# A change to a kernel

A Trainium2 kernel in raw Bass. Each change is traced through the code before it is run; then its result is given, and at the end why.

## The inputs

From the reference program:

~~~python
kernel_name = 'mk_perceiver_d4_seqx_r4_8d9d63'
~~~

The reference program's inputs, by name, type and shape:

~~~text
x: float32 [16, 64, 256]
ctx_1024: float32 [16, 1601, 256]
mask_Bx1x1xS2_fk0: float32 [16, 1, 1, 1601]
mask_BxS2_ik0: int32 [16, 1601]
L0_xattn_Wq: float32 [256, 256]
L0_xattn_bq: float32 [256]
L0_xattn_Wk: float32 [256, 256]
L0_xattn_bk: float32 [256]
L0_xattn_Wv: float32 [256, 256]
L0_xattn_bv: float32 [256]
L0_xattn_Wo: float32 [256, 256]
L0_xattn_bo: float32 [256]
L0_attn_qkv_w: float32 [768, 256]
L0_attn_proj_w: float32 [256, 256]
L0_attn_proj_b: float32 [256]
L0_attn_slopes: float32 [16]
L0_ffn_gate_w: float32 [64, 256]
L0_ffn_gate_bias: float32 [64]
L0_ffn_Wg: float32 [64, 176, 256]
L0_ffn_Wu: float32 [64, 176, 256]
L0_ffn_Wd: float32 [64, 256, 176]
L0_ffn_Sg: float32 [352, 256]
L0_ffn_Su: float32 [352, 256]
L0_ffn_Sd: float32 [256, 352]
L1_xattn_Wq: float32 [256, 256]
L1_xattn_bq: float32 [256]
L1_xattn_Wk: float32 [256, 256]
L1_xattn_bk: float32 [256]
L1_xattn_Wv: float32 [256, 256]
L1_xattn_bv: float32 [256]
L1_xattn_Wo: float32 [256, 256]
L1_xattn_bo: float32 [256]
L1_attn_Wq: float32 [256, 1024]
L1_attn_Wk: float32 [256, 1024]
L1_attn_Wv: float32 [256, 1024]
L1_attn_Wo: float32 [1024, 256]
L1_ffn_fast_b: float32 [16, 16]
L1_ffn_w_fc: float32 [1024, 256]
L1_ffn_w_proj: float32 [256, 1024]
L1_ffn_u: float32 [1024, 16]
L1_ffn_v: float32 [16, 256]
L1_ffn_gate: float32 []
L2_xattn_Wq: float32 [256, 256]
L2_xattn_bq: float32 [256]
L2_xattn_Wk: float32 [256, 256]
L2_xattn_bk: float32 [256]
L2_xattn_Wv: float32 [256, 256]
L2_xattn_bv: float32 [256]
L2_xattn_Wh: float32 [256, 256]
L2_xattn_bh: float32 [256]
L2_attn_lower_bound: float32 [256]
L2_attn_W_in: float32 [256, 768]
L2_attn_b_in: float32 [768]
L2_attn_W_out: float32 [256, 256]
L2_attn_b_out: float32 [256]
L2_attn_gamma: float32 [256]
L2_attn_beta: float32 [256]
L2_ffn_router_w: float32 [256, 14]
L2_ffn_w1: float32 [14, 256, 512]
L2_ffn_b1: float32 [14, 512]
L2_ffn_w2: float32 [14, 512, 256]
L2_ffn_b2: float32 [14, 256]
L3_xattn_Wq: float32 [256, 256]
L3_xattn_bq: float32 [256]
L3_xattn_Wk: float32 [256, 256]
L3_xattn_bk: float32 [256]
L3_xattn_Wv: float32 [256, 256]
L3_xattn_bv: float32 [256]
L3_xattn_Wo: float32 [256, 256]
L3_xattn_bo: float32 [256]
L3_attn_Wq: float32 [256, 256]
L3_attn_bq: float32 [256]
L3_attn_Wk: float32 [256, 256]
L3_attn_bk: float32 [256]
L3_attn_Wv: float32 [256, 256]
L3_attn_bv: float32 [256]
L3_ffn_W1: float32 [1024, 256]
L3_ffn_b1: float32 [1024]
L3_ffn_W2: float32 [256, 1024]
L3_ffn_b2: float32 [256]
L3_ffn_scale: float32 []
~~~

## The kernel

This version passes the check below. Parts that the changes do not touch are left out, as marked.

~~~python
from collections import namedtuple
from contextlib import ExitStack, contextmanager
import numpy as np
import concourse.bass as bass
from concourse import mybir
F32 = mybir.dt.float32
I32 = mybir.dt.int32
F32R = mybir.dt.float32r
ALU = mybir.AluOpType
ACT = mybir.ActivationFunctionType
AX = mybir.AxisListType
P = 128
B, S, D = 16, 64, 256
TOK = B * S
TILES = TOK // P
KC = D // P
HALF = 512
CTX = 1601
# ... lines 19 to 28 left out
        block = mem.enter_context(nc.Block())
# ... lines 30 to 34 left out
class Net:
    def __init__(self, nc, dram, ctx):
# ... lines 37 to 54 left out
        self.ps = [whole[i // 2][:, (i % 2) * 1024:(i % 2) * 1024 + 1024] for i in range(4)]
# ... lines 56 to 74 left out
    def bank(self, i):
        return self.ps[i // 2][:, (i % 2) * 512:(i % 2) * 512 + 512]
# ... lines 77 to 80 left out
        def _(sp):
            sp.dma_start(net.x[:], d["x"].rearrange("(t p) n -> p t n", p=P)).then_inc(loaded, 16)
            sp.dma_start(net.ident[:], d["ident"]).then_inc(loaded, 16)
            sp.dma_start(net.stack2[:], d["stack2"]).then_inc(loaded, 16)
            sp.dma_start(net.parity[:], d["parity"]).then_inc(loaded, 16)
            sp.wait_ge(loaded, 64)
        @block.vector
        def _(dve):
            nc.vector.memset(net.eps[:], EPS).then_inc(eps_set, 1)
            nc.vector.memset(net.ones[:], 1.0).then_inc(eps_set, 1)
            dve.wait_ge(eps_set, 2)
# ... lines 92 to 102 left out
        def _(sp):
            sp.dma_start(gb[:, 0:KC], d[gamma]).then_inc(cols, 16)
            sp.dma_start(gb[:, KC:2 * KC], d[beta]).then_inc(cols, 16)
            net.load_next(sp, *ahead)
        @block.vector
        def _(dve):
            for t in range(TILES):
                nc.vector.bn_stats(stats[:, t, :], src[:, t, :]).then_inc(chain, 1)
            for t in range(TILES):
                dve.wait_ge(chain, t + 1)
                nc.vector.bn_aggr(mv[:, t, :], stats[:, t, :]).then_inc(stats_ready, 1)
            dve.wait_ge(std_ready, 1)
            nc.vector.reciprocal(rstd[:], std[:]).then_inc(chain, 1)
            dve.wait_ge(chain, TILES + 1)
            for t in range(TILES):
                nc.vector.tensor_scalar(xn[:, t, :], src[:, t, :], mv[:, t, 0:1], rstd[:, t:t + 1],
                                        ALU.subtract, ALU.mult).then_inc(xn_ready, 1)
        @block.scalar
        def _(act):
            act.wait_ge(stats_ready, TILES)
            nc.scalar.activation(std[:], mv[:, :, 1], ACT.Sqrt, bias=net.eps[:, 0:1]).then_inc(std_ready, 1)
            act.wait_ge(cols, 32)
            for t in range(TILES):
                act.wait_ge(turned, t + 1)
                for c in range(KC):
                    last = nc.scalar.activation(net.xnT[:, c, t * P:(t + 1) * P], net.bank(t % 8)[:, c * P:(c + 1) * P],
                                                ACT.Identity, scale=gb[:, c:c + 1], bias=gb[:, KC + c:KC + c + 1])
                last.then_inc(taken, 1)
        @block.tensor
        def _(pe):
            for t in range(TILES):
                pe.wait_ge(xn_ready, t + 1)
                for c in range(KC):
                    last = nc.tensor.transpose(net.bank(t % 8)[:, c * P:(c + 1) * P],
                                               xn[:, t, c * P:(c + 1) * P], net.ident[:])
                last.then_inc(turned, 1)
Add = namedtuple("Add", "w bias chunks src w_sb ahead", defaults=(KC, None, None, True))
Query = namedtuple("Query", "w bias wk mask m_rows")
def refresh(net, tag, add=None, query=None, xn=None):
# ... lines 142 to 170 left out
            def _(sp):
                sp.dma_start(wq[:], d[query.w].rearrange("(c p) n -> p c n", p=P)).then_inc(wq_in, 16)
                sp.dma_start(col[:], d[query.bias]).then_inc(wq_in, 16)
                if mask:
                    sp.dma_start(m[:].bitcast(I32) if mask == "mask_int" else m[:], d[mask]).then_inc(mask_in, 16)
                net.load_keys(sp, query.wk)
                if mask:
                    sp.wait_ge(m_high, 1)
                    sp.wait_ge(m_low, 1)
                    sp.dma_start(query.m_rows[:, 0:2], m_parts[:].bitcast(F32)).then_inc(stored, 16)
                    sp.dma_start(query.m_rows[:, 2], m[:]).then_inc(stored, 16)
                    sp.wait_ge(stored, 32)
        if add and add.bias:
            @block.gpsimd
            def _(pool):
                pool.wait_ge(net.next_in, net.next_count)
                for t in range(TILES):
                    nc.gpsimd.tensor_tensor(net.x[:, t, :], net.x[:, t, :], net.next_b[:], ALU.add).then_inc(biased, 1)
# ... lines 189 to 283 left out
def cross_attention(net, tag, wk, bk, wv, bv, qT, m_rows, ahead):
# ... lines 285 to 299 left out
    with ExitStack() as mem, stage(nc, names) as (
# ... lines 301 to 309 left out
        raw = net.sb(tag + "_raw", [P, CTX], ctx=mem)
# ... lines 311 to 332 left out
        def staged(b, k):
            if k == 0:
                return even_raw
            return raw[:] if b else first_raw
# ... lines 337 to 399 left out
        def _(pool):
            if masked:
                nc.gpsimd.memset(side[:].bitcast(F32), 1.0).then_inc(side_set, 1)
            for u in range(2):
                nc.gpsimd.memset(v[:, u].rearrange("p t (h w) -> p (t h) w", w=WINDOW)[:, :, 16:32], 1.0).then_inc(sums_set, 1)
            pool.wait_ge(low_done, 2)
            for b in range(1, B):
                for k in range(KC):
                    pool.wait_ge(high_done, 2 * b + k + 1)
                    nc.gpsimd.tensor_tensor(cl[:, b % 2, k, 0:CTX], staged(b, k), ch[:, b % 2, k, 0:CTX],
                                            ALU.subtract).then_inc(low_done, 1)
        @block.tensor
        def _(pe):
# ... lines 413 to 465 left out
            def weigh(k):
                half, part = (k // 2 - 1) // 2, (k // 2 - 1) % 2
                u, c, bank = half // KC % 2, half % KC, sets[k % 2][0]
                lo, hi = PARTS[part]
# ... lines 470 to 478 left out
            def project_v(k):
# ... lines 480 to 484 left out
                for t in range(lo, hi):
                    w = P if t < KEY_TILES - 1 else LAST_KEYS
                    for c in range(KC):
                        for m, (x, y) in enumerate(((ch, wh), (cl, wh), (ch, wl))):
# ... lines 489 to 491 left out
            def project_k(k):
# ... lines 493 to 498 left out
                for i in range(KC):
                    for n, (w, x) in enumerate(((wh, ch), (wl, ch), (wh, cl))):
# ... lines 501 to 538 left out
        def _(dve):
# ... lines 540 to 564 left out
            def take_weighed(k):
                n = k // 2 - 1
                half, part = n // 2, n % 2
# ... lines 568 to 570 left out
                if part == 0:
# ... lines 572 to 638 left out
            for n, k in enumerate((1, 0)):
# ... lines 640 to 692 left out
            rotary_computed(net, tag, chunks, wts, (qT, kT))
        else:
            rotary_moved(net, tag, chunks, wts, (qT, kT))
        attend_pairs(net, tag, width, chunks, wts[-1], extra_bias, qT, kT, ahead)
def rotary_computed(net, tag, chunks, wts, outs):
    nc, d = net.nc, net.dram
    UNITS = [(t, c, h) for t in range(2) for c in range(chunks) for h in range(2)]
    with ExitStack() as mem, stage(nc, "wq_in wk_in tab_in full taken rotated") as (
            block, wq_in, wk_in, tab_in, full, taken, rotated):
        w = net.sb(tag + "_w", [P, 4, KC, chunks * P], ctx=mem)
        tabs = net.sb(tag + "_rope", [P, 2, S], ctx=mem)
        part = net.sb(tag + "_part", [P, 2, 2, HALF], ctx=mem)
        @block.sync
        def _(sp):
            for n in range(4):
                sp.dma_start(w[:, n], d[wts[n]].rearrange("(c p) n -> p c n", p=P)).then_inc((wq_in, wk_in)[n // 2], 16)
            sp.dma_start(tabs[:], d[tag + "_rope"]).then_inc(tab_in, 16)
        @block.tensor
        def _(pe):
            for n, (t, c, h) in enumerate(UNITS):
                if c == h == 0:
                    pe.wait_ge((wq_in, wk_in)[t], 32)
                if n >= 4:
                    pe.wait_ge(taken, 2 * (n - 3))
                for r in range(2):
                    for k in range(KC):
                        last = nc.tensor.matmul(net.bank(2 * (n % 4) + r), w[:, 2 * t + r, k, c * P:(c + 1) * P],
                                                net.xnT[:, k, h * HALF:(h + 1) * HALF], start=(k == 0), stop=(k == KC - 1))
                last.then_inc(full, 1)
        @block.vector
        def _(dve):
            dve.wait_ge(tab_in, 16)
            for n, (t, c, h) in enumerate(UNITS):
                dve.wait_ge(full, n + 1)
                if n >= 2:
                    dve.wait_ge(rotated, n - 1)
                for r in range(2):
                    nc.vector.tensor_tensor(part[:, n % 2, r].rearrange("p (b s) -> p b s", s=S),
                                            net.bank(2 * (n % 4) + r).rearrange("p (b s) -> p b s", s=S),
                                            spread(tabs[:, r:r + 1], (P, B // 2, S)), ALU.mult).then_inc(taken, 1)
        @block.gpsimd
        def _(pool):
            for n, (t, c, h) in enumerate(UNITS):
                pool.wait_ge(taken, 2 * n + 2)
                nc.gpsimd.tensor_tensor(outs[t][:, c, h * HALF:(h + 1) * HALF], part[:, n % 2, 0], part[:, n % 2, 1],
                                        ALU.add).then_inc(rotated, 1)
def rotary_moved(net, tag, chunks, wts, outs):
    nc, d = net.nc, net.dram
    UNITS = [(t, c) for t in range(2) for c in range(chunks)]
    HALF_HEAD = 32
    BLOCKS = P // HALF_HEAD
    RING = 3
    names = "wq_in wk_in tab_in full raw_ready multiplied turned_done rotated " + " ".join(f"swapped{r}" for r in range(RING))
    with ExitStack() as mem, stage(nc, names) as (
            block, wq_in, wk_in, tab_in, full, raw_ready, multiplied, turned_done, rotated, *swapped):
        w = net.sb(tag + "_w", [P, 2, KC, chunks * P], ctx=mem)
        tabs = net.sb(tag + "_rope", [P, 2, S], ctx=mem)
        raw = net.sb(tag + "_raw", [P, RING, TOK], ctx=mem)
        swap = net.sb(tag + "_swap", [P, RING, TOK], ctx=mem)
        part = net.sb(tag + "_part", [P, RING, 2, TOK], ctx=mem)
        def by_batch(a):
            return a.rearrange("p (b s) -> p b s", s=S)
        def table(r):
            return spread(tabs[:, r:r + 1], (P, B, S))
        @block.sync
        def _(sp):
            for t in range(2):
                sp.dma_start(w[:, t], d[wts[t]].rearrange("(c p) n -> p c n", p=P)).then_inc((wq_in, wk_in)[t], 16)
            sp.dma_start(tabs[:], d[tag + "_rope"]).then_inc(tab_in, 16)
            for n in range(len(UNITS)):
                u = n % RING
                sp.wait_ge(raw_ready, n + 1)
                if n >= RING:
                    sp.wait_ge(turned_done, n - RING + 1)
                for k in range(BLOCKS):
                    to, of = k * HALF_HEAD, (k ^ 1) * HALF_HEAD
                    sp.dma_start(swap[to:to + HALF_HEAD, u], raw[of:of + HALF_HEAD, u]).then_inc(swapped[u], 16)
        @block.tensor
        def _(pe):
            for n, (t, c) in enumerate(UNITS):
# ... lines 773 to 779 stand in the diff
                                                net.xnT[:, k, h * HALF:(h + 1) * HALF], start=(k == 0), stop=(k == KC - 1))
                last.then_inc(full, 1)
        @block.scalar
        def _(act):
            for n in range(len(UNITS)):
# ... lines 785 to 814 stand in the diff
    F = BLOCKS * width
    N = B // 2
    names = ("w_in tab_in masked bias_ready v_full v_ready s_full biased maxed soft p_ready turned pt_ready o_full added "
             "inverted o_ready back_turned done")
    with ExitStack() as mem, stage(nc, names) as (
            block, w_in, tab_in, masked, bias_ready, v_full, v_ready, s_full, biased, maxed, soft, p_ready, turned, pt_ready,
            o_full, added, inverted, o_ready, back_turned, done):
        w = net.qT[:].rearrange("p c n -> p (c n)")[:, 0:2 * KC * F].rearrange("p (o c n) -> p o c n", o=2, c=KC)
        v = net.sb(tag + "_v", [P, B, F], ctx=mem)
        dist = net.sb(tag + "_dist", [P, S], ctx=mem)
        sc = net.sb(tag + "_s", [P, 2, HEADS, S], ctx=mem)
        mx = net.sb(tag + "_mx", [P, HEADS], ctx=mem)
        sums = net.sb(tag + "_sum", [P, HEADS], ctx=mem)
        rs = net.sb(tag + "_rs", [P, 2, HEADS], ctx=mem)
        pT = net.sb(tag + "_pT", [P, BLOCKS, P], ctx=mem)
        o = net.sb(tag + "_o", [P, 2, BLOCKS, width], ctx=mem)
        x_ps = net.ps[2]
        o_ps = net.ps[3].rearrange("p (o n) -> p o n", o=2)[:, :, 0:F]
        if extra_bias == "alibi":
            slopes = net.sb(tag + "_slopes", [P, HEADS], ctx=mem)
            bias = net.sb(tag + "_bias", [P, HEADS, S], ctx=mem)
            qm = net.sb(tag + "_qm", [P, 2, chunks, TOK], ctx=mem)
            s_ps = net.quads[0][:, :, 0:4 * S].rearrange("p j (h s) -> p j h s", s=S)
        else:
            s_ps = net.ps[0].rearrange("p (j h s) -> p j h s", j=2, s=S)
        def place(h):
            if extra_bias == "alibi":
                return h % 8 // 2, h // 8 * 2 + h % 2
            return h % 2, h // 2
        def per_head(a):
            return spread(a.unsqueeze(2), (P, HEADS, S))
        @block.sync
        def _(sp):
            for half in range(2):
                sp.dma_start(w[:, half], d[wv][half].rearrange("(c p) n -> p c n", p=P)).then_inc(w_in, 16)
            sp.dma_start(dist[:], d[tag + "_dist"]).then_inc(tab_in, 16)
            if extra_bias == "alibi":
                sp.dma_start(slopes[:], spread(d["slopes"], (P, HEADS))).then_inc(tab_in, 16)
            net.load_next(sp, *ahead)
        @block.tensor
        def _(pe):
            def scores(n):
                if n:
                    pe.wait_ge(biased, n)
                elif extra_bias == "alibi":
                    pe.wait_ge(masked, 2)
                for h in range(HEADS):
                    j, at = place(h)
                    for e in range(2):
                        tok = slice((2 * n + e) * S, (2 * n + e + 1) * S)
                        if extra_bias == "alibi":
                            r = slice(32 * j, 32 * j + 32)
                            left, right = qm[r, h % 2, h // 8, tok], kT[r, h // 8, tok]
                        else:
                            r = slice(64 * j, 64 * j + 64)
                            left, right = qT[r, at, tok], kT[r, at, tok]
                        last = nc.tensor.matmul(s_ps[e * S:(e + 1) * S, j, at], left, right, start=True, stop=True)
                last.then_inc(s_full, 1)
            def values(b):
                for half in range(2):
                    for k in range(KC):
                        last = nc.tensor.matmul(net.bank(b % 8)[half * S:(half + 1) * S, 0:F], net.xnT[:, k, b * S:(b + 1) * S],
                                                w[:, half, k], start=(k == 0), stop=(k == KC - 1))
                last.then_inc(v_full, 1)
            def turn(n):
                pe.wait_ge(p_ready, n + 1)
                if n >= 2:
                    pe.wait_ge(done, n - 1)
                flat = sc[:, n % 2].rearrange("p h s -> p (h s)")
                for i in range(BLOCKS):
                    last = nc.tensor.transpose(x_ps[:, i * P:(i + 1) * P], flat[:, i * P:(i + 1) * P], net.ident[:])
                last.then_inc(turned, 1)
            def attend(n):
                pe.wait_ge(pt_ready, n + 1)
                pe.wait_ge(v_ready, 2 * n + 2)
                if n:
                    pe.wait_ge(o_ready, n)
                for i in range(BLOCKS):
                    for e in range(2):
                        for half in range(2):
# ... lines 895 to 923 left out
        def _(dve):
            def shift_scores(n):
# ... lines 926 to 933 left out
                else:
                    nc.vector.scalar_tensor_tensor(sc[:, u], net.ps[0].rearrange("p (h s) -> p h s", s=S), 0.125,
# ... lines 936 to 991 left out
def causal_attention(net, tag):
# ... lines 993 to 995 left out
    with ExitStack() as mem, stage(nc, names) as (
# ... lines 997 to 1012 left out
        outs = [net.bank(t % 4)[:, 0:D] for t in range(TILES)]
        @block.sync
        def _(sp):
            sp.dma_start(w[:, 1], d["L3_attn_Wk"].rearrange("(c p) n -> p c n", p=P)).then_inc(wk_in, 16)
            sp.dma_start(w[:, 0], d["L3_attn_Wq"].rearrange("(c p) n -> p c n", p=P)).then_inc(wq_in, 16)
            sp.dma_start(cols[:, 0], d["L3_attn_bq"]).then_inc(bias_in, 16)
            sp.dma_start(cols[:, 1], d["L3_attn_bk"]).then_inc(bias_in, 16)
            sp.dma_start(w[:, 2], d["L3_attn_Wv"].rearrange("(c p) n -> p c n", p=P)).then_inc(wv_in, 16)
            sp.dma_start(bvb[:], spread(d["L3_attn_bv"], (P, D))).then_inc(bias_in, 16)
            sp.dma_start(mask[:], d["causal"]).then_inc(bias_in, 16)
        @block.tensor
        def _(pe):
            def project(h):
                tok = slice(h * HALF, (h + 1) * HALF)
                for i, n in enumerate((1, 0)):
# ... lines 1028 to 1057 left out
            def attend(t):
# ... lines 1059 to 1064 left out
                nc.tensor.matmul(outs[t], pT[:, t], v[:, t], start=True, stop=True).then_inc(o_full, 1)
# ... lines 1066 to 1084 left out
        def _(dve):
# ... lines 1086 to 1097 left out
            def add(t):
                dve.wait_ge(o_full, t + 1)
                dve.wait_ge(inverted, t + 1)
                nc.vector.scalar_tensor_tensor(net.x[:, t], outs[t], total[:, 1, t:t + 1], net.x[:, t], ALU.mult,
# ... lines 1102 to 1119 left out
        def _(act):
            def take(h):
                for i, n in enumerate((1, 0)):
# ... lines 1123 to 1167 left out
        def _(sp):
            sp.dma_start(w[:], d["gate_wT"].rearrange("(c p) n -> p c n", p=P)).then_inc(w_in, 16)
            sp.dma_start(gb[:], spread(d["gate_bias"], (P, E))).then_inc(w_in, 16)
            sp.dma_start(tri[:], spread(d["tri8"].unsqueeze(0), (P, G, G))).then_inc(w_in, 16)
        @block.tensor
        def _(pe):
            pe.wait_ge(w_in, 48)
            for t in range(TILES):
                for k in range(KC):
                    last = nc.tensor.matmul(net.bank(0)[:, t * E:(t + 1) * E], net.xnT[:, k, t * P:(t + 1) * P], w[:, k],
                                            start=(k == 0), stop=(k == KC - 1))
            last.then_inc(logits, 1)
        @block.scalar
        def _(act):
            act.wait_ge(logits, 1)
            nc.scalar.activation(score[:].rearrange("p t e -> p (t e)"), net.bank(0), ACT.Sigmoid).then_inc(sig, 1)
# ... lines 1184 to 1218 left out
def routed_experts(net, tag, xn, score, mask, x_rows, y_rows):
# ... lines 1220 to 1226 left out
    SHARED = 2 * TILES
    UNITS = SHARED + ROUTED_TILES
# ... lines 1229 to 1232 left out
    with ExitStack() as mem, stage(nc, names) as (
# ... lines 1234 to 1239 left out
        before = net.sb(tag + "_before", [P, P], ctx=mem)
# ... lines 1241 to 1274 left out
        table = net.bank(0)[:, 0:P]
# ... lines 1276 to 1326 left out
        def _(pe):
# ... lines 1328 to 1368 left out
            def index(t):
                pe.wait_ge(ones_made, 2 * t + 2)
                for k in range(K):
                    last = nc.tensor.matmul(table, of_row[:, t % 2, k], of_tile[:, t % 2, k], start=(t == k == 0),
# ... lines 1373 to 1381 left out
            for n in range(-3, UNITS):
                if SHARED <= n + 3 < UNITS:
                    turn(n + 3)
                if 0 <= n + 2 < UNITS:
# ... lines 1386 to 1388 left out
                if 0 <= n + 1 < UNITS:
# ... lines 1390 to 1393 left out
        def _(dve):
# ... lines 1395 to 1441 left out
            def index():
                dve.wait_ge(ones_used, TILES)
                link(nc.vector.scalar_tensor_tensor(spare[:], table, 0.0, pair[:, PAIRED + P:], ALU.is_equal, ALU.mult))
                link(nc.vector.scalar_tensor_tensor(to_pair[:], table, -1.0, spare[:], ALU.add, ALU.add))
# ... lines 1446 to 1473 left out
            for n in range(-3, UNITS):
                if SHARED <= n + 3 < UNITS:
# ... lines 1476 to 1480 left out
                if 0 <= n + 2 < UNITS:
# ... lines 1482 to 1498 left out
        def _(act):
# ... lines 1500 to 1509 left out
            for n in range(-3, UNITS):
                if 0 <= n + 2 < UNITS:
                    silu(n + 2)
                if 0 <= n + 1 < UNITS:
# ... lines 1514 to 1529 left out
        before = net.sb(tag + "_before", [P, P], ctx=mem)
# ... lines 1531 to 1584 left out
        def _(pool):
            nc.gpsimd.memset(zero[:], 0.0).then_inc(zero_set, 1)
            pool.wait_ge(cleared, 16)
            pool.wait_ge(slots_known, 1)
            for t in range(TILES):
                pool.indirect_dma_start(x_rows, bass.IndirectOffsetOnAxis(ap=slot_i[:, t:t + 1], axis=0), xn[:, t, :],
                                        None).then_inc(scattered, 16)
            pool.wait_ge(stored, 16 * TOP1_TILES)
            for t in range(TILES):
                pool.indirect_dma_start(yt[:, t, :], None, y_rows,
                                        bass.IndirectOffsetOnAxis(ap=slot_i[:, t:t + 1], axis=0)).then_inc(back[t], 16)
# ... lines 1596 to 1719 left out
def ternary_hidden(net, tag, wprT):
# ... lines 1721 to 1726 left out
    with ExitStack() as mem, stage(nc, names) as (
# ... lines 1728 to 1742 left out
        def part(n, h):
# ... lines 1744 to 1746 left out
        def _(sp):
            for n, name in enumerate(("L1_ffn_w_fc", "L1_ffn_w_proj")):
                rows = d[name].rearrange("(t p) n -> p t n", p=P)
                for h in range(2):
                    sp.dma_start(w[n][:, part(n, h)], rows[:, part(n, h)]).then_inc(w_in[n][h], 16)
                if n == 0:
                    sp.dma_start(v[:], d["L1_ffn_v"]).then_inc(rank_in, 16)
                    sp.dma_start(fbT[:], d["L1_ffn_fbT"]).then_inc(rank_in, 16)
                    sp.dma_start(uT[:], d["L1_ffn_uT"]).then_inc(rank_in, 16)
                    sp.dma_start(gate[:], spread(d["L1_ffn_gate"], (R, 1))).then_inc(rank_in, 16)
        @block.vector
        def _(dve):
# ... lines 1759 to 1763 left out
            def rounded(n, h):
                s = part(n, h)
# ... lines 1766 to 1775 left out
            for h in range(2):
                rounded(0, h)
                qh = q[0][:, part(0, h)]
                nc.vector.tensor_tensor(qh, qh, w[0][:, part(0, h)], ALU.add).then_inc(fc_rounded, 1)
# ... lines 1780 to 1887 left out
        def _(sp):
            w_rows = d["L2_attn_W_in"].rearrange("(c p) n -> p c n", p=P)
            sp.dma_start(w[:, :, 4 * P:], w_rows[:, :, 4 * P:]).then_inc(w_in, 16)
            sp.dma_start(bcols[:], d["L2_attn_b_in"]).then_inc(tables_in, 16)
            sp.dma_start(lb[:], d["L2_attn_lb"]).then_inc(tables_in, 16)
            sp.wait_ge(w_in, 16)
            sp.dma_start(w[:, :, 0:4 * P], w_rows[:, :, 0:4 * P]).then_inc(w_in, 16)
# ... lines 1895 to 1913 left out
        def _(act):
            act.wait_ge(tables_in, 32)
            for n in range(12):
                c, tok = FORGET_FIRST[n // 2], slice((n % 2) * HALF, (n % 2 + 1) * HALF)
                act.wait_ge(made, n + 1)
                nc.scalar.activation(net.actT[:, c, tok], net.bank(n % 8), ACT.Silu if c < 2 else ACT.Sigmoid,
                                     bias=bcols[:, c:c + 1]).then_inc(taken, 1)
            for t in range(TILES):
                act.wait_ge(turned, t + 1)
                nc.scalar.activation(y[:, t, :], net.bank(t)[:, 0:D], ACT.Copy).then_inc(y_taken, 1)
# ... lines 1924 to 1965 left out
        def _(pool):
            pool.wait_ge(u_ready, 4)
            nc.gpsimd.tensor_copy(half_at(rev, 1, B - 1), half_at(u, 1, B - 1)).then_inc(pool_step, 1)
            for n in range(1, B):
                m = B - 1 - n
                pool.wait_ge(pool_step, n)
                nc.gpsimd.tensor_tensor(ptmp[:], half_lam_at(1, m), half_at(rev, 1, m + 1), ALU.mult).then_inc(pool_mul, 1)
                pool.wait_ge(pool_mul, n)
                nc.gpsimd.tensor_tensor(half_at(rev, 1, m), ptmp[:], half_at(u, 1, m), ALU.add).then_inc(pool_step, 1)
def lora_ffn(net, tag, out):
# ... lines 1976 to 1978 left out
    with ExitStack() as mem, stage(nc, names) as (
# ... lines 1980 to 2018 left out
        def _(pool):
            nc.gpsimd.memset(pick_e2[:], 0.0).then_inc(cleared, 1)
            nc.gpsimd.memset(pick_g[:], 0.0).then_inc(cleared, 1)
            pool.wait_ge(bias_in, 16)
            for t in range(TILES):
                nc.gpsimd.tensor_tensor(net.x[:, t, :], net.x[:, t, :], b2[:], ALU.add).then_inc(biased, 1)
        @block.vector
        def _(dve):
# ... lines 2027 to 2046 left out
            for n, (pick, first, picked) in enumerate(((pick_e2, 9, e2_picked), (pick_g, 10, g_picked))):
# ... lines 2048 to 2146 left out
        def _(act):
            act.wait_ge(table_in, 80)
            for h in range(2):
                for c in range(8):
                    act.wait_ge(made, 8 * h + c + 1)
                    nc.scalar.activation(net.actT[:, c, h * HALF:(h + 1) * HALF], hidden_bank(h, c // 4, c % 4), ACT.Gelu,
                                         bias=b1[:, c:c + 1]).then_inc(taken, 1)
# ... lines 2154 to 2160 left out
        def _(sp):
            for t in range(TILES):
                sp.wait_ge(taken, t + 1)
                for e in range(2):
                    sp.dma_start(scratch[2 * t + e].rearrange("h s f -> s h f"),
                                 a[e * S:(e + 1) * S, t, :].rearrange("p (h f) -> p h f", f=16)).then_inc(stored, 16)
            sp.wait_ge(stored, 32 * TILES)
            flat = scratch.rearrange("b h s f -> (b h s f)").rearrange("(t p n) -> p t n", p=P, n=D)
            sp.dma_start(r[:], flat).then_inc(loaded, 16)
        @block.tensor
        def _(pe):
            for t in range(TILES):
                for c in range(KC):
                    last = nc.tensor.transpose(net.bank(t)[:, c * P:(c + 1) * P], net.actT[:, c, t * P:(t + 1) * P],
                                               net.ident[:])
                last.then_inc(turned, 1)
            pe.wait_ge(loaded, 16)
            pe.wait_ge(taken, TILES)
            for t in range(TILES):
                for c in range(KC):
                    last = nc.tensor.transpose(net.bank(t)[:, c * P:(c + 1) * P], r[:, t, c * P:(c + 1) * P], net.ident[:])
                last.then_inc(turned_back, 1)
        @block.scalar
        def _(act):
            for t in range(TILES):
                act.wait_ge(turned, t + 1)
                nc.scalar.activation(a[:, t, :], net.bank(t)[:, 0:D], ACT.Copy).then_inc(taken, 1)
            for t in range(TILES):
                act.wait_ge(turned_back, t + 1)
                nc.scalar.activation(net.actT[:, 0:KC, t * P:(t + 1) * P],
                                     net.bank(t)[:, 0:D].rearrange("p (c n) -> p c n", c=KC), ACT.Copy).then_inc(taken_back, 1)
def program(nc, dram, out, only=None):
    with ExitStack() as ctx:
        net = Net(nc, dram, ctx)
# ... lines 2195 to 2249 left out
ROUTED_TILES = (TOK * 8 + 64 * (P - 1)) // P
# ... lines 2251 to 2314 left out
        both = np.concatenate([gate.transpose(0, 2, 1), up.transpose(0, 2, 1)], 2).reshape(n, KC, P, 352)
        both = both.transpose(0, 2, 1, 3).reshape(n, P, -1)
# ... lines 2317 to 2368 left out
~~~

## The check

Each version is built for the chip and then run in the instruction-level simulator with its race detector on. The run must end, and the outputs must be finite and agree with the reference within bounds. A version can fail by a data race, a semaphore race, a deadlock, NaN or inf, wrong values, a read of memory that it has not written, or a refusal by the build. The simulator fills memory that was never written with NaN and refuses most reads of bytes that still belong to an earlier tile.

## Change 1, to the kernel above

~~~diff
--- before.py
+++ after.py
@@ -773,7 +773,7 @@
                 if c == 0:
                     pe.wait_ge((wq_in, wk_in)[t], 16)
                 if n >= 4:
-                    pe.wait_ge(raw_ready, n - 3)
+                    pe.wait_ge(multiplied, n - 3)
                 for h in range(2):
                     for k in range(KC):
                         last = nc.tensor.matmul(net.bank(2 * (n % 4) + h), w[:, t, k, c * P:(c + 1) * P],
@@ -785,30 +785,29 @@
                 u = n % RING
                 act.wait_ge(full, n + 1)
                 if n >= RING:
-                    act.wait_ge(multiplied, n - RING + 1)
                     act.wait_ge(swapped[u], 16 * BLOCKS * (n // RING))
                 nc.scalar.activation(raw[:, u], net.ps[n % 4], ACT.Copy).then_inc(raw_ready, 1)
         @block.vector
         def _(dve):
             dve.wait_ge(tab_in, 16)
-            for n in range(len(UNITS) + 1):
+            for n in range(len(UNITS) + 2):
                 if n < len(UNITS):
                     dve.wait_ge(raw_ready, n + 1)
                     if n >= RING:
                         dve.wait_ge(rotated, n - RING + 1)
-                    nc.vector.tensor_tensor(by_batch(part[:, n % RING, 0]), by_batch(raw[:, n % RING]), table(0),
+                    nc.vector.tensor_tensor(by_batch(part[:, n % RING, 0]), by_batch(net.ps[n % 4]), table(0),
                                             ALU.mult).then_inc(multiplied, 1)
-                if n:
+                if 1 <= n <= len(UNITS):
                     m = n - 1
                     dve.wait_ge(swapped[m % RING], 16 * BLOCKS * (m // RING + 1))
                     nc.vector.tensor_tensor(by_batch(part[:, m % RING, 1]), by_batch(swap[:, m % RING]), table(1),
                                             ALU.mult).then_inc(turned_done, 1)
-        @block.gpsimd
-        def _(pool):
-            for n, (t, c) in enumerate(UNITS):
-                pool.wait_ge(multiplied, n + 1)
-                pool.wait_ge(turned_done, n + 1)
-                nc.gpsimd.tensor_tensor(outs[t][:, c], part[:, n % RING, 0], part[:, n % RING, 1], ALU.add).then_inc(rotated, 1)
+                if n >= 2:
+                    m = n - 2
+                    t, c = UNITS[m]
+                    dve.wait_ge(turned_done, m + 1)
+                    nc.vector.tensor_tensor(outs[t][:, c], part[:, m % RING, 0], part[:, m % RING, 1], ALU.add).then_inc(rotated, 1)
+            dve.wait_ge(rotated, len(UNITS))
 def attend_pairs(net, tag, width, chunks, wv, extra_bias, qT, kT, ahead):
     nc, d = net.nc, net.dram
     BLOCKS = HEADS // 2
~~~

### Trace

**Step 1. Inventory, all in `rotary_moved`.**
- Hunk 1, PE: the wait before reuse of `net.bank(2 * (n % 4) + h)` changes from `raw_ready` to `multiplied`, same count `n - 3`.
- Hunk 2a, ACT: the wait `multiplied, n - RING + 1` before writing `raw[:, u]` goes. The wait on `swapped[u]` stays.
- Hunk 2b, DVE: the loop grows to `len(UNITS) + 2`. The first product reads PSUM `net.ps[n % 4]` instead of `raw`. The second product is guarded by `1 <= n <= len(UNITS)`.
- Hunk 2c: the Pool block goes. Its add moves to DVE for `m = n - 2`, behind `turned_done, m + 1`, incrementing `rotated`. A closing wait on `rotated` is added.

No tile, shape or semaphore name is new. `net.ps[0]` holds `(j h s)` with j=2, s=64 in 1024 columns, which suggests 16 heads, 8 chunks and 16 units. The counts below hold for any length of at least four.

**Step 2. PSUM reuse by PE.** Can PE overwrite `ps[n % 4]` while ACT or DVE still reads it? PE fills banks 2*(n%4) and 2*(n%4)+1, which are the two halves of `ps[n % 4]`. At n=4, PE waits `multiplied >= 1`, so DVE's product 0 has finished reading `ps[0]`. That product ran after `dve.wait_ge(raw_ready, n + 1)`, i.e. `raw_ready >= 1`, so ACT's copy of `ps[0]` had completed too. At n=9 the wait is `multiplied >= 6`, which is unit 5, and 5%4 = 9%4 = 1. At n=15 it is 12, unit 11, and both map to 3. The one wait covers both readers.

**Step 3. Bank collision between ACT and DVE.** Both now read the same PSUM unit, and the Trainium skill's PSUM page warns that even read against read on one bank and quadrant collides. Unit n: ACT copies and increments `raw_ready` on completion; DVE waits for n+1 before reading. ACT may then be on unit n+1, in `ps[(n+1) % 4]`, which has different banks. ACT returning to the same banks needs `full` of unit n+4, which needs `multiplied >= n+1`. The three engines therefore stay on separate banks.

**Step 4. Operand legality.** `by_batch(net.ps[n % 4])` splits 1024 columns into (16, 64), matching `table(0)` as (P, B, S) and the view of `part`. It is the only PSUM input; the table and output lie in SBUF. `rotary_computed` already multiplies PSUM by the same kind of table on VectorE. ACT's source was the whole `net.ps[n % 4]`, so the two-bank extent is unchanged. The add has two SBUF inputs from `part`, both starting on partition 0, so no quadrant mismatch arises. The product reads exactly what `raw` was a plain copy of, so the values are equal.

**Step 5. The dropped ACT wait.** Who still reads `raw[:, u]`? Only SP's DMAs: `raw[of:of + HALF_HEAD, u]`. At n=3, ACT waits `swapped[0] >= 64`, the full count of unit 0's four DMAs. At n=10 (slot 1) it waits 64*3 = 192, for units 1, 4 and 7. At n=15 (slot 0) it waits 320, for units 0, 3, 6, 9 and 12. Unit n's own DMAs cannot contribute early, because SP waits `raw_ready >= n+1`, which follows this very write. The removed wait protected a read that no longer exists.

**Step 6. DVE loop, first trips.**
- n=0: product 0 after `raw_ready >= 1`.
- n=1: product 1; turn 0 after `swapped[0] >= 64`.
- n=2: product 2; turn 1 after `swapped[1] >= 64`; add 0 after `turned_done >= 1`.
- n=3: `raw_ready >= 4` and `rotated >= 1`. Add 0 was issued in trip 2, so the second can be met.

In general trip n needs `rotated >= n-2`, and trip n-1 issues add n-3, the (n-2)th increment. The wait always points backwards on DVE's own queue.

Last trips for 16 units: n=15 does product 15, turn 14, add 13; n=16 does turn 15, add 14; n=17 does add 15 with `UNITS[15]`. The guard keeps turn 16 from being issued, and `rotated` ends at 16, meeting the closing wait.

**Step 7. Could the engines wait in a circle?** ACT 3 needs `full >= 4` and unit 0's DMAs, which need only `raw_ready >= 1`. SP 3 needs `turned_done >= 1`, turn 0 in trip 1, which needs product 1 and those DMAs. PE 4 needs product 0. For a middle trip, DVE 8 needs ACT 8. ACT 8 needs `full >= 9` and the DMAs of unit 5. PE 8 needs product 4. SP 5 needs `turned_done >= 3`, which is turn 2 in trip 3. All of those lie before trip 8, so the chain descends.

**Step 8. Add reading the first product without a wait on `multiplied`.** Pool waited both semaphores; DVE waits only `turned_done >= m + 1`. Does that cover `part[:, m % RING, 0]`? The skill warns that same-engine read-after-write needs a semaphore. Here turn m is queued after product m on the same VectorE queue, with product m+1 between them, and the add waits for turn m's completion. The skill describes that queue as strict FIFO, and turn m's completion therefore lies past product m. All `turned_done` increments come from DVE in order: in trip n at most n have been issued, and the awaited n-1 denotes turn n-2. The dependency is carried by a later completion on the same queue.

**Step 9. Slot reuse in `part` and `swap`.** Product n overwrites `part[.., 0]` last read by add n-3, awaited by `rotated >= n-2`. Turn n-1 overwrites half 1 last read by add n-4, already covered by that same wait. In trip 16 no `rotated` wait runs, but turn 15 needs add 12 (count 13), and trip 15 waited for 13. `swap[:, u]` is rewritten by SP after `turned_done >= n-2`, turn n-3. No slot is lapped.

**Step 10. End of stage.** The stage helper's lines are left out. On the printed lines, the final `dve.wait_ge(rotated, len(UNITS))` makes all writes to `outs` land before DVE leaves. Final `swapped` counts are awaited by the last turns, and these precede the adds. No remaining wait depended on the Pool block except `rotated`, whose increments DVE now supplies.

**Step 11. Weighing.** No fault was found. The riskiest new access is DVE's read of `net.ps[n % 4]` beside ACT's read and PE's refill; `dve.wait_ge(raw_ready, n + 1)` and `pe.wait_ge(multiplied, n - 3)` close it. A smaller residue is step 8's reliance on VectorE completion order. The forecast is that this version passes.

Verdict before the run: it passes the check (chance of passing: 92 in 100).

### Result

The version passed the check. It also gave the right result on a Trainium2 chip.

## Why change 1 passed

A near version failed with a data race:

~~~text
PsumBankConflict: PSUM bank conflict (core 0): Activation READ(banks0) and the earlier DVE READ(banks0) both use PSUM bank 0, partitions 0-31, and nothing orders them: the earlier instruction is DVE instruction #3177 and engine Activation is only synchronized with DVE instructions through #3176.
Prior Instruction I-35213 : DVE TensorTensor wait:S[full_34963]>=1 out=[dt.float32@a1_part_set:[[6144, 128], [1, 1024]]] in=[dt.float32@banks0_set:[[2048, 128], [1, 1024]], dt.float32@a1_rope_set:[[128, 128], [0, 16], [1, 64]]] op=AluOpType.mult  update:S[multiplied_34965]++1
[cut]
~~~

From that version to this one:

~~~diff
--- before.py
+++ after.py
@@ -774,5 +774,4 @@
                     pe.wait_ge((wq_in, wk_in)[t], 16)
                 if n >= 4:
-                    pe.wait_ge(raw_ready, n - 3)
                     pe.wait_ge(multiplied, n - 3)
                 for h in range(2):
@@ -794,5 +793,5 @@
             for n in range(len(UNITS) + 2):
                 if n < len(UNITS):
-                    dve.wait_ge(full, n + 1)
+                    dve.wait_ge(raw_ready, n + 1)
                     if n >= RING:
                         dve.wait_ge(rotated, n - RING + 1)
~~~

The easiest place to break is the direct PSUM read. ACT copies `net.ps[n % 4]` into `raw`, and DVE now multiplies from the same two banks. `dve.wait_ge(raw_ready, n + 1)` makes DVE start only after ACT's copy of that unit has completed. ACT returns to those banks only for unit n+4. PE must first pass `pe.wait_ge(multiplied, n - 3)`, so DVE has finished reading by then. That one wait also covers ACT's read, because `multiplied` follows `raw_ready`.

The near version shows what the DVE wait prevents. Its product waited on `full, n + 1`, which PE gives to ACT and DVE alike. The message names DVE TensorTensor I-35213 with `full` >= 1, which is unit 0, reading `banks0`, and an Activation READ of bank 0, partitions 0-31. ACT is synchronized only through DVE #3176, while the product is #3177. The Activation is not printed in full; it is likely the copy to `raw[:, u]`.

The Trainium skill's PSUM page and the message give the same rule: two engines may not use one bank and quadrant unordered, even when both only read. The dropped ACT wait on `multiplied` guarded DVE's read of `raw`, which no longer exists; SP's reads stay covered by `swapped[u]`.

The trace in hindsight. The forecast was right. Step 3 decided it: it took read against read as a hazard and closed it with DVE's wait on `raw_ready`, the line whose absence made the near version's fault; the near version's other difference, an extra PE wait on `raw_ready`, is not needed here because `multiplied` follows `raw_ready`. Step 2 correctly extended the order to PE's refill.

Step 8 has one false detail: "with product m+1 between them". For the last unit there is no next product; turn 14 and add 13 (with the assumed 16 units) stand between product 15 and turn 15. Its conclusion stands.

The count of 16 units in step 1 was inferred, not printed, though the recurrences hold without it. Step 10 rested on the left-out stage helper. The pass settles for the checker that step 8's order without a `multiplied` wait is accepted; the chip run gave the right result.

To carry over. When a VectorE read moves from an SBUF copy to the PSUM banks that ScalarE is copying, check that a wait on the copy's own semaphore orders the two reads, since a shared wait on the matmul leaves them free to collide. Then check that PE's refill wait covers the later reader.
